# A change to a kernel

A Trainium2 kernel in raw Bass. Each change is traced through the code before it is run; then its result is given, and at the end why.

## The inputs

From the reference program:

~~~python
kernel_name = 'mk_xattn_seq_d4_seqx_r8_47b00c'
~~~

The reference program's inputs, by name, type and shape:

~~~text
x: float32 [16, 56, 256]
ctx_1024: float32 [16, 1500, 128]
pos_1xS: int32 [1, 56]
mask_BxS2_bk0: bool [16, 1500]
mask_BxS_ik0: int32 [16, 56]
L0_xattn_W_mem: float32 [256, 128]
L0_xattn_W_gate: float32 [256, 512]
L0_xattn_b_gate: float32 [256]
L0_xattn_norm_w: float32 [256]
L1_xattn_ln_q_g: float32 [256]
L1_xattn_ln_q_b: float32 [256]
L1_xattn_Wq: float32 [256, 1024]
L1_xattn_Wkv: float32 [128, 2048]
L1_xattn_Wo: float32 [1024, 256]
L1_xattn_attn_gate: float32 [1]
L1_xattn_ln_ff_g: float32 [256]
L1_xattn_ln_ff_b: float32 [256]
L1_xattn_W1: float32 [256, 1024]
L1_xattn_W2: float32 [1024, 256]
L1_xattn_ff_gate: float32 [1]
L2_xattn_ln_in_w: float32 [256]
L2_xattn_ln_post_attn_w: float32 [256]
L2_xattn_ln_post_cross_w: float32 [256]
L2_xattn_v_qkv: float32 [256, 768]
L2_xattn_l_qkv: float32 [256, 768]
L2_xattn_v_dense: float32 [256, 256]
L2_xattn_l_dense: float32 [256, 256]
L2_xattn_cq_w: float32 [256, 128]
L2_xattn_ckv_w: float32 [128, 256]
L2_xattn_cdense_w: float32 [128, 256]
L2_xattn_v_gate: float32 [256, 688]
L2_xattn_v_up: float32 [256, 688]
L2_xattn_v_down: float32 [688, 256]
L2_xattn_l_gate: float32 [256, 688]
L2_xattn_l_up: float32 [256, 688]
L2_xattn_l_down: float32 [688, 256]
L3_xattn_ln_q_g: float32 [256]
L3_xattn_ln_q_b: float32 [256]
L3_xattn_Wq: float32 [256, 1024]
L3_xattn_Wkv: float32 [128, 2048]
L3_xattn_Wo: float32 [1024, 256]
L3_xattn_attn_gate: float32 [1]
L3_xattn_ln_ff_g: float32 [256]
L3_xattn_ln_ff_b: float32 [256]
L3_xattn_W1: float32 [256, 1024]
L3_xattn_W2: float32 [1024, 256]
L3_xattn_ff_gate: float32 [1]
~~~

## The kernel

This version passes the check below. Parts that the changes do not touch are left out, as marked.

~~~python
import numpy as np
import concourse.bass as bass
from concourse import mybir
from concourse.alu_op_type import AluOpType as ALU
from contextlib import ExitStack
F32 = mybir.dt.float32
F32R = mybir.dt.float32r
BF16 = mybir.dt.bfloat16
U8 = mybir.dt.uint8
I32 = mybir.dt.int32
ACT = mybir.ActivationFunctionType
AX = mybir.AxisListType
B, S, D, C, KEYS = 16, 56, 256, 128, 1500
PAD = 64
TOKENS = B * S
# ... lines 16 to 19 left out
RT = HQ // 128
KP, KT = 125, 12
CH = 3
CHK = KEYS // CH
QUAD = 4 * S
PAIR = 2 * S
# ... lines 26 to 35 left out
HALF = B // 2
L0U = B // 2
U = B * RT
GROUPS = ((0, 2), (2, 2), (4, 3))
NG = len(GROUPS)
G = B * NG
# ... lines 42 to 52 left out
    def wait_ge(self, sem, value):
        if value > self.most.get(sem.name, 0):
            self.most[sem.name] = value
            self.e.wait_ge(sem, value)
# ... lines 57 to 71 left out
def build(nc, io, out):
    with ExitStack() as ctx:
        def sem(name):
            return ctx.enter_context(nc.semaphore(name))
        def sbuf(name, width, dt=F32, scope=ctx):
            return scope.enter_context(nc.sbuf_tensor(name, [128, width], dt))[:, :]
        psum = [ctx.enter_context(nc.psum_tensor(f"bank{i}", [128, 512], F32)) for i in range(8)]
        X = sbuf("x_nat", NT * D).rearrange("p (t d) -> p t d", t=NT)
        QO_flat = sbuf("q_and_o", B * HQ)
        QO = QO_flat.rearrange("p (b r) -> p b r", b=B)
# ... lines 82 to 114 left out
        KN_high = [sbuf(f"keys_nat_high{i}", KT * C, F32R, scope=att) for i in range(2)]
        loaded = ExitStack()
        kt_raw = [sbuf(f"ctx_T{i}", KEYS, scope=loaded) for i in range(2)]
        kn_raw = [sbuf(f"ctx_nat{i}", KT * C, scope=loaded) for i in range(2)]
        loaded.close()
        KTs = [KT_high, [sbuf(f"keys_T_low{i}", KEYS, F32R, scope=att) for i in range(2)]]
        KNs = [KN_high, [sbuf(f"keys_nat_low{i}", KT * C, F32R, scope=att) for i in range(2)]]
# ... lines 122 to 127 left out
        n_zeros = sbuf("n_zeros", CHK, BF16, scope=narrow)
# ... lines 129 to 134 left out
        CK = [sbuf(f"n_keys{i}", KEYS, scope=narrow) for i in range(2)]
        KT2 = [sbuf(f"n_ctx_T{i}", KEYS, scope=narrow) for i in (1, 0)][::-1]
        CV = [x.rearrange("p (k c) -> p k c", k=KT) for x in
              [sbuf(f"n_values{i}", KT * C, scope=narrow) for i in range(2)] + [QO_flat[:, 12672:12672 + KT * C]]]
        narrow.close()
        def w3(lo, k, n):
            return W[:, lo:lo + k * n].rearrange("p (k n) -> p k n", k=k)
# ... lines 142 to 150 left out
        w_mem = L0W[:, 0:2 * C].rearrange("p (k c) -> p k c", k=2)
# ... lines 152 to 156 left out
        kn0 = [QO_flat[:, 4 * KEYS + i * KT * C:4 * KEYS + (i + 1) * KT * C] for i in range(4)]
        at0 = 4 * KEYS + 4 * KT * C
        q0T_flat = QO_flat[:, at0:at0 + B * PAD]
        q0T = q0T_flat.rearrange("p (b q) -> p b q", b=B)
        mcT = QO_flat[:, at0 + B * PAD:at0 + B * PAD + TOKENS]
        mc_nat = A[:, 8 * TOKENS:8 * TOKENS + NT * D].rearrange("p (t d) -> p t d", t=NT)
        fused = A[:, 10 * TOKENS:10 * TOKENS + NT * D].rearrange("p (t d) -> p t d", t=NT)
        g_wq, g_wkT = w3(0, 2, INNER), w3(2048, 8, C)
# ... lines 165 to 172 left out
        wcq, wck, wcv, wcd = w3(8960, 2, C), value_w[:, 0:C], value_w[:, C:2 * C], value_w[:, 2 * C:2 * C + D]
# ... lines 174 to 176 left out
        VB = QO_flat[:, 4096:8192].rearrange("p (b j c) -> p b j c", b=B, j=8)
        KB = [QO_flat[:, at:at + 4 * HALF_ROWS].rearrange("p (b k n) -> p b k n", b=2, k=2)
              for at in (8192, 8192 + 4 * HALF_ROWS)]
        SS_flat = [QO_flat[:, at:at + 1024] for at in (11776, 12800)]
# ... lines 181 to 183 left out
        ST = [A[:, at:at + 1024].rearrange("p (j r) -> p j r", j=8) for at in (2048, 3072)]
        OT = A[:, 4096:4096 + 2 * TOKENS].rearrange("p (k n) -> p k n", k=2)
        cqT = QO_flat[:, 4 * KT * QUAD:4 * KT * QUAD + B * S]
        cxT = QO_flat[:, 4 * KT * QUAD + B * S:4 * KT * QUAD + 2 * B * S]
        HT = A.rearrange("p (x n) -> p x n", x=12)
# ... lines 189 to 223 left out
        s_n_own, s_n_sum, s_n_out, s_n_zero = sem("s_n_own"), sem("s_n_sum"), sem("s_n_out"), sem("s_n_zero")
        s_n_rrc = sem("s_n_recip_rows_out")
# ... lines 226 to 334 left out
        def bank(i):
            return psum[i % 8]
# ... lines 337 to 348 left out
        def dve_rows(e, on, n, h):
            ts = tiles_of(h)
            on.wait_ge(*n.stat[TILES[h][-1]])
            src, eps, scale = ((mean_var[:, ts, 1], 1e-5, 1.0) if n.kind == "layer"
                               else (st[:, 3, ts], 1e-6, 1.0 / D))
            e.tensor_scalar(st[:, 0, ts], src, scale, eps, ALU.mult, ALU.add).then_inc(s_row, 1)
# ... lines 355 to 374 left out
        def dve_norm_out(e, on, n, h):
            for i, dst, width, k in turned(n, h):
                on.wait_ge(*prod.made[i])
                e.tensor_scalar(dst, bank(i)[:, 0:width], vec(n.g, k), None, ALU.mult).then_inc(s_emptied_dve, 1)
# ... lines 379 to 387 left out
        def act_norm_out(e, on, n, h):
            for i, dst, width, k in turned(n, h):
                on.wait_ge(*prod.made[i])
                e.activation(dst, bank(i)[:, 0:width], ACT.Identity, scale=vec(n.g, k),
# ... lines 392 to 417 left out
        def empty(e, on, i, me, dst, src, scale):
# ... lines 419 to 421 left out
            if me == "act":
                e.activation(dst, src, ACT.Copy, scale=scale).then_inc(s_emptied_act, 1)
            else:
                e.tensor_scalar(dst, src, scale, None, ALU.mult).then_inc(s_emptied_dve, 1)
# ... lines 426 to 443 left out
        ctx_rows = io["ctx"].rearrange("b (p k) c -> b p (k c)", p=KP)
        def sp_l0_keysT(e, on):
            for b in range(B):
# ... lines 447 to 449 left out
        def act_l0_keys(e, on, u):
            for b in (2 * u, 2 * u + 1):
                if u >= 2:
                    on.wait_ge(s_pv, u - 1)
                for lo, hi in ((0, 112), (112, KP)):
                    e.dma_start(kn0[b % 4][lo:hi, :], ctx_rows[b, lo:hi, :]).then_inc(s_l0_kn[b % 4], 16)
        def pe_l0(e, on):
            for s in range(L0U + 2):
                if s < L0U:
                    for c in range(CH):
                        for n in range(2):
# ... lines 461 to 463 left out
                            x = e.matmul(psum[c][64 * n:64 * n + 64, 0:CHK], q0T_flat[:, PAD * b:PAD * b + PAD],
                                         kt0[b % 4][:, c * CHK:(c + 1) * CHK], start=True, stop=True)
                        x.then_inc(s_sc, 1)
                if s >= 2:
# ... lines 468 to 471 left out
                    for n in range(2):
                        b = 2 * u + n
                        on.wait_ge(s_l0_kn[b % 4], 32 * (b // 4 + 1))
                        for k in range(KT):
                            x = e.matmul(psum[6 + u % 2][:, PAD * n:PAD * n + PAD],
                                         kn0[b % 4][0:KP, k * C:(k + 1) * C],
                                         l0_p_T[u % 2][0:KP, k, PAD * n:PAD * n + PAD],
                                         start=(k == 0), stop=(k == KT - 1))
                    x.then_inc(s_pv, 1)
                if 1 <= s <= L0U:
                    u = s - 1
                    on.wait_ge(s_l0_norm, 2 * u + 2)
                    for c in range(CH):
# ... lines 485 to 488 left out
                        for k in range(4):
                            x = e.transpose(psum[3 + c][0:KP, 128 * k:128 * k + 128],
                                            l0_scores[u % 2][:, (4 * c + k) * KP:(4 * c + k + 1) * KP], ident)
                        x.then_inc(s_tr, 1)
            join(e, on, J["l0"])
        def l0_evacuate(e, on, u, c, done):
            on.wait_ge(s_tr, 3 * u + c + 1)
            on.wait_ge(s_pv, u - 1)
            dst = l0_p_T[u % 2][0:KP, 4 * c:4 * c + 4, 0:128]
            src = psum[3 + c][0:KP, :].rearrange("p (k r) -> p k r", k=4)
            x = e.copy(dst, src) if c < 2 else e.tensor_copy(dst, src)
# ... lines 500 to 514 left out
        def dve_l0(e, on):
            for s in range(L0U + 2):
                if s < L0U:
                    for c in range(CH):
# ... lines 519 to 521 left out
                        e.tensor_tensor_reduce(
                            out=l0_scores[s % 2][:, c * CHK:(c + 1) * CHK], in0=psum[c][:, 0:CHK],
                            in1=l0_zeros[:, c * CHK:(c + 1) * CHK], scale=1.0, scalar=-BIG,
# ... lines 525 to 528 left out
                if s >= 2:
                    u = s - 2
                    on.wait_ge(s_pv, u + 1)
                    e.tensor_copy(mcT[:, PAIR * u:PAIR * u + PAIR].rearrange("p (b q) -> p b q", b=2),
                                  psum[6 + u % 2][:, 0:128].rearrange("p (b q) -> p b q", b=2)[:, :, 0:S]
# ... lines 534 to 632 left out
        def pe_queries(e, on, g):
            norm_out(on, g.q_norm, 0)
            on.wait_ge(s_w[f"l{g.l}a"], 48)
            for kind, *at in g.order:
                if kind == "turn":
                    pe_transposes(e, on, g.q_norm, 1)
                elif kind == "q":
                    j, half = at
# ... lines 641 to 648 left out
                else:
                    j, half, hh = at
# ... lines 651 to 657 left out
        def out_queries(e, on, g, me):
            for kind, *at in g.order:
# ... lines 660 to 662 left out
                elif kind == "q":
                    j, half = at
                    i = g.q[j, half]
                    empty(e, on, i, me, tokens(qT, j, half), bank(i)[:, 0:HALF * S], DH ** -0.5)
                else:
                    j, half, hh = at
# ... lines 669 to 671 left out
        class Cross:
            def __init__(self, n):
                self.n = n
                self.u0, self.g0, self.b0 = n * U, n * G, n * B
# ... lines 676 to 711 left out
            def keysT(self, b, c):
                return s_kt, 2 * (self.n * (B - 1) * CH + (b - 1) * CH + c + 1)
            def keys(self, b, c):
                return s_kn, 2 * (self.n * (B - 1) * CH + (b - 1) * CH + c + 1)
# ... lines 716 to 730 left out
        def sp_cross(e, on, x, first):
# ... lines 732 to 735 left out
            def keys(b):
                if b >= 2:
                    on.wait_ge(*x.sums((b - 1) * NG - 1))
                for lo, hi in ((0, 112), (112, KP)):
                    e.dma_start(kn_raw[b % 2][lo:hi, :], ctx_rows[b, lo:hi, :]).then_inc(s_knl[b % 2], 16)
# ... lines 741 to 747 left out
            else:
                mask(1)
                for b in range(2, B):
                    mask(b), keysT(b), keys(b)
        def pe_cross(e, on, x):
            def scores(u):
                g, b = group_of(u), u // RT
                lo = column(u)
                on.wait_ge(*(x.q(g) if g else x.first(FIRST_Q)))
                for c in range(CH):
# ... lines 758 to 760 left out
                    cols = slice(c * CHK, (c + 1) * CHK)
                    for n, (i, j) in enumerate(((0, 0), (0, 1), (1, 0))):
                        m = e.matmul(psum[c][:, 0:CHK], QSs[i][g % 2][:, lo:lo + 128],
                                     KTs[j][b % 2][:, cols], start=(n == 0), stop=(n == 2))
                    m.then_inc(s_sc, 1)
            def sums(g, part, of):
# ... lines 767 to 769 left out
                for k in range(KT * part // of, KT * (part + 1) // of):
                    cols = slice(k * C, (k + 1) * C)
                    on.wait_ge(*(x.keys(b, k // 4) if b else x.first(FIRST_KN[k // 4])))
                    on.wait_ge(*x.low(us[-1], k // 4))
                    for n, (i, j) in enumerate(((0, 0), (0, 1), (1, 0))):
                        m = e.matmul(psum[6 + g % 2][:, cols_g], KNs[i][b % 2][0:KP, cols],
                                     PTs[j][g % 2][0:KP, k, cols_g], start=(k == 0 and n == 0),
# ... lines 777 to 779 left out
            def transposes(u):
                on.wait_ge(*x.exp(u))
                for c in range(CH):
                    if u:
                        on.wait_ge(*x.low(u - 1, c))
                    for k in range(4):
                        m = e.transpose(psum[3 + c][0:KP, 128 * k:128 * k + 128],
                                        SB[u % 2][:, (4 * c + k) * KP:(4 * c + k + 1) * KP], ident)
                    m.then_inc(s_tr, 1)
            def spread(g):
# ... lines 790 to 792 left out
                for i, u in enumerate(us):
                    on.wait_ge(*x.recip(u))
                    m = e.transpose(psum[6 + g % 2][:, 128 * i:128 * i + 128],
# ... lines 796 to 806 left out
        def act_cross(e, on, x):
            def first_high(k, dst, src, sem, value):
                on.wait_ge(sem, value)
                e.copy(dst, src).then_inc(s_fh, 1)
            def keysT(c):
                cols = slice(c * CHK, (c + 1) * CHK)
# ... lines 813 to 816 left out
            for c in range(CH):
                cols = slice(4 * c * C, 4 * (c + 1) * C)
                first_high(FIRST_KN[c], KNs[0][0][0:KP, cols], kn_raw[0][0:KP, cols],
                           *x.keys_loaded(0))
            for s in range(U + 1):
                u = s - 1
                if u >= 0:
                    g = group_of(u)
                    lo = column(u)
                    if g >= 2:
                        on.wait_ge(*x.sums(g - 2))
                    for c in range(CH):
                        on.wait_ge(*x.transposed(u, c))
                        e.copy(PTs[0][g % 2][0:KP, 4 * c:4 * c + 4, lo:lo + 128],
                               psum[3 + c][0:KP, :].rearrange("p (k r) -> p k r", k=4)).then_inc(s_eh, 1)
                    if units_of(g)[-1] == u:
# ... lines 833 to 836 left out
                        e.copy(inverse[g % 2][:, 0:n], psum[6 + g % 2][:, 0:n]).then_inc(s_in, 1)
# ... lines 838 to 841 left out
        def dve_cross(e, on, x):
            def first_low(k, dst, src, high):
                on.wait_ge(*x.first_high(k))
                e.tensor_tensor(dst, src, high.bitcast(F32), ALU.subtract).then_inc(s_fl, 1)
            def keysT(c):
                cols = slice(c * CHK, (c + 1) * CHK)
# ... lines 848 to 851 left out
            for c in range(CH):
                cols = slice(4 * c * C, 4 * (c + 1) * C)
                first_low(FIRST_KN[c], KNs[1][0][0:KP, cols], kn_raw[0][0:KP, cols],
                          KNs[0][0][0:KP, cols])
            def maxima(u):
# ... lines 857 to 862 left out
                for c in range(CH):
                    on.wait_ge(*x.scores(u, c))
                    e.tensor_tensor_reduce(
                        out=SB[u % 2][:, c * CHK:(c + 1) * CHK], in0=psum[c][:, 0:CHK],
                        in1=mb[:, c * CHK:(c + 1) * CHK], scale=1.0, scalar=-BIG,
# ... lines 868 to 870 left out
            def o_out(g):
                us, b = units_of(g), g // NG
                lo, n = 128 * (us[0] % RT), 128 * len(us)
                acc = psum[6 + g % 2]
                on.wait_ge(*x.sums(g))
                on.wait_ge(*x.inverse(g))
                e.tensor_tensor(QO[:, b, lo:lo + n], acc[:, 0:n], inverse[g % 2][:, 0:n], ALU.mult).then_inc(s_ov, 1)
            for s in range(U + 4):
# ... lines 879 to 889 left out
                if 0 <= u < U:
                    g = group_of(u)
                    lo = column(u)
                    for c in range(CH):
                        high = PTs[0][g % 2][0:KP, 4 * c:4 * c + 4, lo:lo + 128]
                        low = PTs[1][g % 2][0:KP, 4 * c:4 * c + 4, lo:lo + 128]
                        on.wait_ge(*x.high(u, c))
                        e.tensor_tensor(low, psum[3 + c][0:KP, :].rearrange("p (k r) -> p k r", k=4),
                                        high.bitcast(F32), ALU.subtract).then_inc(s_el, 1)
        def pool_cross(e, on, x):
            def cut(high, low, src, sem, value, moving=False):
                if moving:
                    e.tensor_copy(high, src).then_inc(sem, 1)
                else:
                    e.tensor_scalar(high, src, 1.0, 1.0, ALU.mult, ALU.mult).then_inc(sem, 1)
                on.wait_ge(sem, value - 1)
                e.tensor_tensor(low, src, high.bitcast(F32), ALU.subtract).then_inc(sem, 1)
            def keysT(b, c):
                cols = slice(c * CHK, (c + 1) * CHK)
# ... lines 909 to 913 left out
            def keys(b, c):
                cols = slice(4 * c * C, 4 * (c + 1) * C)
# ... lines 916 to 918 left out
                cut(KNs[0][b % 2][0:KP, cols], KNs[1][b % 2][0:KP, cols], kn_raw[b % 2][0:KP, cols],
                    *x.keys(b, c))
            def q(g):
                us = units_of(g)
                lo, n = 128 * (us[0] % RT), 128 * len(us)
                if g >= 2:
                    on.wait_ge(*x.scores(units_of(g - 2)[-1], 2))
                cut(QSs[0][g % 2][:, 0:n], QSs[1][g % 2][:, 0:n], QO[:, g // NG, lo:lo + n], *x.q(g), moving=True)
# ... lines 927 to 932 left out
            for s in range(U):
# ... lines 934 to 936 left out
                if b + 1 < B:
                    if 0 < j <= CH:
                        keysT(b + 1, j - 1)
                    elif j > CH:
# ... lines 941 to 1042 left out
        def sp_l2a(e, on):
# ... lines 1044 to 1046 left out
            e.dma_start(value_w[:, 0:2 * C], io["L2_ckv_w"]).then_inc(w, 16)
            e.dma_start(wcd, io["L2_cdense_w"]).then_inc(w, 16)
        def dve_flags(e, on, i):
# ... lines 1050 to 1057 left out
            e.tensor_scalar(onehot[0:S, :].rearrange("p (b q) -> p b q", b=B),
                            posf[0:S, :].rearrange("p (o q) -> p o q", o=1).to_broadcast([S, B, S]),
# ... lines 1060 to 1077 left out
        PAIRS = B // 2
        FRONT = NT + 4
        def front_bank(k):
            return psum[(in_norm.parts[0][0, 0] + k) % 8]
        F_DENSE, F_QK, F_TURN, F_VAL, F_SCORES, F_WEIGHTS = 0, 1, 2, 3, 4, 6
        def pe_front(e, on):
# ... lines 1084 to 1093 left out
            def values(p):
                on.wait_ge(s_sco, p - 2)
                on.wait_ge(s_val_out, 4 * p)
                for b in range(2):
                    at = PAIR * p + S * b
                    for k in range(4):
                        wv = wqkv[:, k, 2 * D:3 * D].rearrange("p (j h c) -> p h j c", h=2, c=HD2)
                        for hh in range(2):
                            x = e.matmul(front_bank(F_VAL)[64 * hh:64 * hh + S, 128 * b:128 * b + 128],
                                         XT[:, k, at:at + S], wv[:, hh], start=(k == 0), stop=(k == 3))
# ... lines 1104 to 1111 left out
            def scores(p):
# ... lines 1113 to 1117 left out
                for k in range(2):
                    for b in range(2):
                        at = PAIR * p + S * b
                        x = e.matmul(front_bank(F_SCORES + k)[64 * b:64 * b + 64, 0:HALF_ROWS],
                                     QKT[:, k, at:at + 64], KB[p % 2][:, b, k, :], start=True, stop=True)
# ... lines 1123 to 1130 left out
            def sums(p):
# ... lines 1132 to 1134 left out
                for b in range(2):
                    for j in range(8):
                        at = 64 * (2 * (j // 4) + b)
                        x = e.matmul(front_bank(F_VAL)[32 * (j % 4):32 * (j % 4) + 32, at:at + S],
# ... lines 1139 to 1225 left out
        def dve_front(e, on):
            on.wait_ge(s_back, 4)
            qk = front_bank(F_QK)[:, :].rearrange("p (h c) -> p h c", c=HD2)
            def turn_table(t, lo, n):
                return rope[:, t, lo:lo + n].rearrange("p (o c) -> p o c", o=1).to_broadcast([128, 32, n])
            def rotate(t):
                on.wait_ge(s_qk, t + 1)
                on.wait_ge(s_turned, t - 1)
                e.tensor_tensor(rotA[t % 2].rearrange("p (h c) -> p h c", c=HD2), qk, turn_table(t, 0, HD2),
                                ALU.mult).then_inc(s_rot, 1)
                for d in range(2):
                    e.tensor_tensor(
                        rotB[t % 2].rearrange("p (h c) -> p h c", c=HD2)[:, :, 8 * d:8 * d + 8],
                        qk[:, :, 8 - 8 * d:16 - 8 * d],
                        turn_table(t, HD2 + 8 * d, 8),
                        ALU.mult).then_inc(s_rot, 1)
            def shift(t):
                rows = SS[t % 2][:, :, 0:S]
                on.wait_ge(s_ssc, t + 1)
                on.wait_ge(s_stp, t - 1)
                for k in range(2):
                    e.tensor_tensor(
                        SS[t % 2][:, 8 * k:8 * k + 8, 0:S],
                        front_bank(F_SCORES + k)[:, 0:HALF_ROWS].rearrange("p (h q) -> p h q", h=8),
                        causal.rearrange("p (o q) -> p o q", o=1).to_broadcast([128, 8, S]),
                        ALU.add).then_inc(s_s1, 1)
                on.wait_ge(s_s1, 4 * t + 2)
                e.tensor_reduce(self_st[:, t % 2, 0, :], rows, AX.X, ALU.max).then_inc(s_s1, 1)
                on.wait_ge(s_s1, 4 * t + 3)
                e.tensor_tensor(rows, rows, self_spread(self_st[:, t % 2, 0, :]), ALU.subtract).then_inc(s_s1, 1)
            def normalise(t):
                rows = SS[t % 2][:, :, 0:S]
                on.wait_ge(s_se, t + 1)
                e.tensor_reduce(self_st[:, t % 2, 1, :], rows, AX.X, ALU.add).then_inc(s_s2, 1)
                on.wait_ge(s_s2, 3 * t + 1)
                e.reciprocal(self_st[:, t % 2, 2, :], self_st[:, t % 2, 1, :]).then_inc(s_s2, 1)
                on.wait_ge(s_s2, 3 * t + 2)
                e.tensor_tensor(rows, rows, self_spread(self_st[:, t % 2, 2, :]), ALU.mult).then_inc(s_s2, 1)
            def residual(t):
                on.wait_ge(s_den, t + 1)
                for m in range(2):
                    on.wait_ge(s_res, 2 * t + m)
                    e.scalar_tensor_tensor(X[:, t, :], front_bank(F_DENSE)[:, D * m:D * m + D], expert[:, m, t:t + 1],
                                           X[:, t, :], ALU.mult, ALU.add).then_inc(s_res, 1)
                on.wait_ge(s_res, 2 * t + 2)
                dve_stats(e, on, cross_norm, t)
            for s in range(FRONT):
                if 2 <= s < PAIRS + 2:
                    normalise(s - 2)
                if s < NT:
                    rotate(s)
                if s == 0:
                    dve_norm_out(e, on, in_norm, 1)
                if 1 <= s <= PAIRS:
                    shift(s - 1)
                if s == PAIRS + 1:
                    dve_rows(e, on, cross_norm, 0)
                    dve_norm_out(e, on, cross_norm, 0)
                if s >= 4:
                    residual(s - 4)
            dve_rows(e, on, cross_norm, 1)
            for half, i in enumerate(cq_prod):
                if half:
                    dve_norm_out(e, on, cross_norm, 1)
                empty(e, on, i, "dve", cqT[:, HALF * S * half:HALF * S * (half + 1)], bank(i)[:, 0:HALF * S],
                      CHD ** -0.5)
            join(e, on, J["l2q"])
        def pool_front(e, on):
            for s in range(PAIRS + 1):
                if s:
                    p = s - 1
                    on.wait_ge(s_turned_out, min(p + 1, NT))
                    on.wait_ge(s_ssc, p - 1)
                    for k in range(2):
                        for b in range(2):
                            at = PAIR * p + S * b
                            e.tensor_tensor(
                                KB[p % 2][:, b, k, :].rearrange("p (h q) -> p h q", h=8),
                                QKT[:, 2 + k, at:at + S].rearrange("p (o q) -> p o q", o=1).to_broadcast([128, 8, S]),
                                head16.rearrange("p (h o) -> p h o", o=1).to_broadcast([128, 8, S]),
                                ALU.mult).then_inc(s_sq, 1)
                if s < NT:
                    on.wait_ge(s_rot, 3 * s + 3)
                    e.tensor_tensor(rotA[s % 2], rotA[s % 2], rotB[s % 2], ALU.add).then_inc(s_rot_sum, 1)
            join(e, on, J["l2q"])
# ... lines 1311 to 1317 stand in the diff
            return s_n_sc, 4 * s + r + 1
        def n_maximum(s, r):
            return s_n_mx, 4 * s + r + 1
        def n_exp(quad, r):
            return s_n_ex, 4 * quad + r + 1
        def n_filled(quad, t):
            return s_n_tr, 12 * quad + t + 1
        def n_fill_out(quad, t):
            return (s_n_pd, 3 * quad + t // 4 + 1) if t % 4 == 3 else (s_n_pa, 9 * quad + t - t // 4 + 1)
        def n_fills(on, quad, upto):
            last = [t for t in range(upto + 1) if t % 4 == 3]
            if last:
                on.wait_ge(*n_fill_out(quad, last[-1]))
            on.wait_ge(*n_fill_out(quad, upto - 1 if upto % 4 == 3 else upto))
        def n_unit(quad, r):
            return n_scores[(4 * quad + r) % 10]
        def n_fills_of(s):
            return (s - 4) // 3, range(4 * ((s - 4) % 3), 4 * ((s - 4) % 3) + 4)
        def n_sums_of(s):
            return ((s - 10) // 6, 4 * ((s - 10) % 6)) if s >= 10 and (s - 10) % 6 < 3 else (B, 0)
        def n_products_of(s):
            b, j = s // 6 + 1, s % 6
            return [(b, 2 * j - 2), (b, 2 * j - 1)] if 1 <= j <= 3 and b < B else []
        def sp_narrow(e, on):
            for b in range(B):
                if b == 1:
                    on.wait_ge(s_join, ENGINES * J["l2q"])
                if b >= 2:
                    on.wait_ge(s_n_prod, 6 * (b - 1))
# ... lines 1347 to 1363 stand in the diff
                b, hh, c = s // 6, s % 6 // 3, s % 3
                on.wait_ge(s_n_q, b + 1)
                on.wait_ge(*n_prod_out(b, c))
                for r in range(4):
                    if s:
                        on.wait_ge(*n_maximum(s - 1, r))
                    else:
                        on.wait_ge(*n_prod_out(0, r))
                    rows = slice(32 * r, 32 * r + 32)
                    e.matmul(psum[r][0:PAIR, 0:CHK], n_q[b % 2][rows, PAIR * hh:PAIR * hh + PAIR],
                             CK[b % 2][rows, c * CHK:(c + 1) * CHK], start=True, stop=True).then_inc(s_n_sc, 1)
            def fill(quad, t):
                r, x = t // 3, t % 3
                on.wait_ge(*n_exp(quad, r))
                ahead = 12 * quad + t - 2
                if ahead >= 0:
                    on.wait_ge(*n_fill_out(ahead // 12, ahead % 12))
                else:
                    on.wait_ge(*n_prod_out(0, 4 + t))
                for k in range(4):
                    at = (4 * x + k) * KP
                    m = e.transpose(psum[4 + t % 2][0:KP, PAIR * k:PAIR * k + PAIR],
                                    n_unit(quad, r)[0:PAIR, at:at + KP], ident[0:PAIR, 0:PAIR])
                m.then_inc(s_n_tr, 1)
            def sums(b, lo):
# ... lines 1389 to 1395 stand in the diff
                        m = e.matmul(psum[6][32 * r:32 * r + 32, 0:QUAD], CV[b % 3][0:KP, k, 32 * r:32 * r + 32],
                                     n_p_T[b % 2][0:KP, r, k, :], start=(k == 0), stop=(k == KT - 1))
                if lo + 2 == KT:
# ... lines 1399 to 1405 stand in the diff
                on.wait_ge(s_n_rtc, b + 1)
                for i in range(2):
                    m = e.matmul(psum[7][:, 384:384 + S], pick[0:8, i, :], n_rcT[0:8, i * S:i * S + S],
                                 start=(i == 0), stop=(i == 1))
                m.then_inc(s_n_rr, 1)
            on.wait_ge(s_w["l2a"], 48)
            for i in range(6):
                product(0, i)
            for s in range(SLOTS + 7):
                quad, ts = n_fills_of(s)
                made, (b, lo) = n_products_of(s), n_sums_of(s)
                if s < SLOTS:
                    scores(s)
                for half in range(2):
                    if 0 <= quad < QUADS:
                        fill(quad, ts[2 * half])
                        fill(quad, ts[2 * half + 1])
                    if made:
                        product(*made[half])
                    if b < B:
                        sums(b, lo + 2 * half)
                if 10 <= s and (s - 10) % 6 == 0 and b < B:
                    recip_T(b)
# ... lines 1429 to 1445 stand in the diff
                e.tensor_copy(dst, src).then_inc(s_n_prod_dve, 1)
        def n_fill(e, on, quad, t):
            b, hh, r, x = quad // 2, quad % 2, t // 3, t % 3
            on.wait_ge(*n_filled(quad, t))
            if b >= 2:
                on.wait_ge(s_n_pv, b - 1)
            dst = n_p_T[b % 2][0:KP, r, 4 * x:4 * x + 4, PAIR * hh:PAIR * hh + PAIR]
            src = psum[4 + t % 2][0:KP, 0:4 * PAIR].rearrange("p (k n) -> p k n", k=4)
            if t % 4 == 3:
                e.tensor_copy(dst, src).then_inc(s_n_pd, 1)
            else:
                e.copy(dst, src).then_inc(s_n_pa, 1)
        def act_narrow(e, on):
            def exp(quad, r):
                on.wait_ge(s_n_nx, quad + 1)
                if quad >= 2:
                    on.wait_ge(s_n_rc, quad - 1)
                unit = n_unit(quad, r)[0:PAIR]
                e.activation(unit, unit, ACT.Exp, bias=n_st[0:PAIR, quad % 2, r, 3:4],
                             accum_out=n_st[0:PAIR, quad % 2, r, 4:5]).then_inc(s_n_ex, 1)
            for i in (1, 3, 5):
                n_product_out(e, on, 0, i)
            for s in range(SLOTS + 7):
                done = s // 3 - 1
                quad, ts = n_fills_of(s)
                if 0 <= done < QUADS:
                    exp(done, (0, 2, 3)[s % 3])
                if 0 <= quad < QUADS:
                    for t in ts[0:3]:
                        n_fill(e, on, quad, t)
                if 0 <= done < QUADS and s % 3 == 0:
                    exp(done, 1)
                for b, i in n_products_of(s)[1:]:
                    n_product_out(e, on, b, i)
                b, lo = n_sums_of(s)
                if b < B and lo == 0:
                    on.wait_ge(s_n_rt, b + 1)
                    on.wait_ge(s_n_rr, b)
                    e.copy(n_rcT[0:8, :], psum[7][0:8, 0:PAIR]).then_inc(s_n_rtc, 1)
        def dve_narrow(e, on):
            def maxima(s):
                quad, c = s // 3, s % 3
                for r in range(4):
                    on.wait_ge(*n_scored(s, r))
                    n = 4 * quad + r - 10
                    if n >= 0:
                        on.wait_ge(*n_filled(n // 4, 3 * (n % 4) + 2))
                    if quad >= 2:
                        on.wait_ge(*n_exp(quad - 2, 3))
                    e.tensor_tensor_reduce(
                        out=n_unit(quad, r)[0:PAIR, c * CHK:(c + 1) * CHK], in0=psum[r][0:PAIR, 0:CHK],
                        in1=n_zeros[0:PAIR, :], scale=1.0, scalar=-BIG, op0=ALU.add, op1=ALU.max,
                        accum_out=n_st[0:PAIR, quad % 2, r, c:c + 1]).then_inc(s_n_mx, 1)
                if c == 2:
                    on.wait_ge(*n_maximum(s, 3))
                    e.tensor_reduce(n_st[0:PAIR, quad % 2, :, 3], n_st[0:PAIR, quad % 2, :, 0:3], AX.X, ALU.max,
                                    negate=True).then_inc(s_n_nx, 1)
            def recip(quad):
                b, hh = quad // 2, quad % 2
                on.wait_ge(*n_exp(quad, 3))
                if b >= 2:
                    on.wait_ge(s_n_rt, b - 1)
                e.reciprocal(n_rc[0:PAIR, b % 2, 4 * hh:4 * hh + 4], n_st[0:PAIR, quad % 2, :, 4]).then_inc(s_n_rc, 1)
            def output(b):
                on.wait_ge(s_n_pv, b + 1)
                own = n_own.rearrange("p (h q) -> p h q", h=4)
                e.tensor_tensor(own, psum[6][:, 0:QUAD].rearrange("p (h q) -> p h q", h=4),
                                head4.rearrange("p (h o) -> p h o", o=1).to_broadcast([128, 4, S]),
                                ALU.mult).then_inc(s_n_own, 1)
                on.wait_ge(s_n_own, b + 1)
                e.tensor_reduce(n_sum, n_own.rearrange("p (h q) -> p q h", h=4), AX.X, ALU.add).then_inc(s_n_sum, 1)
                on.wait_ge(s_n_sum, b + 1)
                e.tensor_tensor(cxT[:, S * b:S * b + S], n_rows, n_sum, ALU.mult).then_inc(s_n_out, 1)
            on.wait_ge(s_n_zero, 1)
            for i in (0, 2, 4):
                n_product_out(e, on, 0, i)
            for s in range(SLOTS + 7):
# ... lines 1523 to 1528 stand in the diff
                    n_product_out(e, on, b, i)
                if 0 <= quad < QUADS:
                    n_fill(e, on, quad, ts[3])
                b, lo = n_sums_of(s)
                if b < B and lo == 8:
# ... lines 1534 to 1541 stand in the diff
            for b in range(B):
                if b >= 2:
                    on.wait_ge(*n_scored(6 * (b - 1) - 1, 3))
                e.tensor_tensor(
                    n_q[b % 2].rearrange("p (h q) -> p h q", h=4),
                    cqT[:, S * b:S * b + S].rearrange("p (o q) -> p o q", o=1).to_broadcast([128, 4, S]),
                    head4.rearrange("p (h o) -> p h o", o=1).to_broadcast([128, 4, S]), ALU.mult).then_inc(s_n_q, 1)
        def sp_l2b(e, on):
            on.wait_ge(s_join, ENGINES * J["l2"])
            w = s_w["l2b"]
            for m, x in enumerate("vl"):
                for n, name in enumerate(("gate", "up")):
                    at = 4 * m + 2 * n
                    e.dma_start(wgu[:, at:at + 2, :],
                                io[f"L2_{x}_{name}"].rearrange("(k p) n -> p k n", p=128)).then_inc(w, 16)
                e.dma_start(wdown[:, 6 * m:6 * m + 5, :],
                            io[f"L2_{x}_down"][0:640, :].rearrange("(k p) n -> p k n", p=128)).then_inc(w, 16)
                e.dma_start(wdown[0:II - 640, 6 * m + 5, :], io[f"L2_{x}_down"][640:II, :]).then_inc(w, 16)
        def pe_l2post(e, on):
            for t, i in enumerate(cd_prod):
                bank_free(on, i)
                e.matmul(bank(i)[:, 0:D], cxT[:, 128 * t:128 * t + 128], wcd, start=True,
                         stop=True).then_inc(s_made, 1)
            pe_transposes(e, on, post_norm, 0)
        def act_l2post(e, on):
            for h in range(2):
                act_masked_rows(e, on, post_norm, h)
        def dve_l2post(e, on):
            for h in range(2):
                dve_residual(e, on, cd_prod, None, post_norm, TILES[h])
                dve_rows(e, on, post_norm, h)
            dve_norm_out(e, on, post_norm, 0)
        def pe_mlp(e, on):
            norm_out(on, post_norm, 0)
            on.wait_ge(s_w["l2b"], 128)
            for kind, *at in gu_order:
                if kind == "turn":
                    pe_transposes(e, on, post_norm, 1)
                    continue
                m, n, half = at
                i0, rows = IT[n]
                if half:
                    norm_out(on, post_norm, 1)
                for a, name in enumerate(("gate", "up")):
                    i = gu_prod[name, m, n, half]
                    bank_free(on, i)
                    for k in range(2):
                        x = e.matmul(bank(i)[0:rows, 0:HALF * S], wgu[:, 4 * m + 2 * a + k, i0:i0 + rows],
                                     tokens(XT, 2 * m + k, half), start=(k == 0), stop=(k == 1))
                    x.then_inc(s_made, 1)
            last = len(IT) - 1
            for t, i in enumerate(dn_prod):
                if t == NT - 1:
                    pe_transposes(e, on, g3.q_norm, 0)
                for half in halves(t):
                    on.wait_ge(*prod.emptied[gu_prod["up", 1, last, half]])
                bank_free(on, i)
                for m in range(2):
                    for n, (_, rows) in enumerate(IT):
                        x = e.matmul(bank(i)[:, 0:D], HT[0:rows, 6 * m + n, 128 * t:128 * t + 128],
                                     wdown[0:rows, 6 * m + n, :], start=(m == 0 and n == 0),
                                     stop=(m == 1 and n == last))
                x.then_inc(s_made, 1)
        def act_mlp(e, on):
            for kind, *at in gu_order:
                if kind == "gu":
                    m, n, half = at
                    rows = IT[n][1]
                    i = gu_prod["gate", m, n, half]
                    on.wait_ge(*prod.made[i])
                    e.activation(tokens(HT[0:rows], 6 * m + n, half), bank(i)[0:rows, 0:HALF * S],
                                 ACT.Silu).then_inc(s_emptied_act, 1)
            act_root(e, on, g3.q_norm.var, 0)
            act_norm_out(e, on, g3.q_norm, 0)
            act_root(e, on, g3.q_norm.var, 1)
        def dve_mlp(e, on):
            for kind, *at in gu_order:
                if kind == "turn":
                    dve_norm_out(e, on, post_norm, 1)
                    continue
                m, n, half = at
                rows = IT[n][1]
                i = gu_prod["up", m, n, half]
                dst = tokens(HT[0:rows], 6 * m + n, half)
                on.wait_ge(*prod.made[i])
                on.wait_ge(*prod.emptied[gu_prod["gate", m, n, half]])
                e.tensor_tensor(dst, bank(i)[0:rows, 0:HALF * S], dst, ALU.mult).then_inc(s_emptied_dve, 1)
# ... lines 1629 to 1743 left out
def kernel(**inputs):
# ... lines 1745 to 1747 left out
    key_order = np.arange(KEYS).reshape(KP, KT).T.reshape(-1)
    types = np.zeros((B, S, 2), np.int32)
# ... lines 1750 to 1795 left out
    return np.ascontiguousarray(o.swapaxes(0, 1).reshape(B, S, D))
~~~

## The check

Each version is built for the chip and then run in the instruction-level simulator with its race detector on. The run must end, and the outputs must be finite and agree with the reference within bounds. A version can fail by a data race, a semaphore race, a deadlock, NaN or inf, wrong values, a read of memory that it has not written, or a refusal by the build. The simulator fills memory that was never written with NaN and refuses most reads of bytes that still belong to an earlier tile. The race detector takes semaphore waits and drains, with what follows from them, as order. Queue order serves between TensorE's matmuls and transposes, except in the row-tile case below; on another engine it does not order a compute instruction's write after an earlier compute instruction's read, whatever the distance. It also counts as data races, when nothing orders them, two engines on one PSUM bank and 32-partition quadrant, reads included; two matmuls from different row tiles of one tiling mode into one bank and quadrant; and two Pool instructions in which different Q7 cores both read or both write the same 16 partitions, the cores being counted from each operand's start partition. A wait on an engine's compute instruction covers its earlier compute instructions. Most reads of SBUF or PSUM bytes last written under another tensor's name are refused, padding included.

## Change 1, to the kernel above

~~~diff
--- before.py
+++ after.py
@@ -1311,7 +1311,7 @@
         SLOTS = 6 * B
         QUADS = 2 * B
         def n_prod_bank(b, i):
-            return psum[i] if b == 0 else psum[7]
+            return psum[i] if b == 0 else psum[7 - i % 2]
         def n_prod_out(b, i):
             return (s_n_prod_act, 3 * b + i // 2 + 1) if i % 2 else (s_n_prod_dve, 3 * b + i // 2 + 1)
         def n_scored(s, r):
@@ -1347,17 +1347,22 @@
                 e.dma_start(KT2[b % 2], io["ctxT"][b]).then_inc(s_n_ctx[b % 2], 16)
         def pe_narrow(e, on):
             def product(b, i):
-                bank7 = n_prod_bank(b, i)
+                at_bank = n_prod_bank(b, i)
                 on.wait_ge(s_n_ctx[b % 2], 16 * (b // 2 + 1))
-                if b >= 1:
-                    on.wait_ge(*(n_prod_out(b, i - 1) if i else n_prod_out(b - 1, 5)))
-                    on.wait_ge(s_n_rrc, b - 2)
+                if b >= 1 and i >= 2:
+                    on.wait_ge(*n_prod_out(b, i - 2))
+                elif b >= 2:
+                    on.wait_ge(*n_prod_out(b - 1, 4 + i))
+                    if i == 0:
+                        on.wait_ge(s_n_rrc, b - 2)
+                    else:
+                        on.wait_ge(s_n_own, b - 1)
                 if i < 3:
-                    m = e.matmul(bank7[:, 0:CHK], wck, KT2[b % 2][:, i * CHK:(i + 1) * CHK], start=True, stop=True)
+                    m = e.matmul(at_bank[:, 0:CHK], wck, KT2[b % 2][:, i * CHK:(i + 1) * CHK], start=True, stop=True)
                 else:
                     for k in range(4):
                         at = (4 * (i - 3) + k) * KP
-                        m = e.matmul(bank7[0:KP, C * k:C * k + C], KT2[b % 2][:, at:at + KP], wcv,
+                        m = e.matmul(at_bank[0:KP, C * k:C * k + C], KT2[b % 2][:, at:at + KP], wcv,
                                      start=True, stop=True)
                 m.then_inc(s_n_prod, 1)
             def scores(s):
@@ -1389,7 +1394,8 @@
                 n_fills(on, 2 * b, 11)
                 n_fills(on, 2 * b + 1, 11)
                 on.wait_ge(*n_prod_out(b, 3 + lo // 4))
-                if b and lo == 0:
+                if lo == 0:
+                    on.wait_ge(*n_prod_out(min(b + 2, B - 1), 5))
                     on.wait_ge(s_n_own, b)
                 for k in range(lo, lo + 2):
                     for r in range(4):
@@ -1399,7 +1405,7 @@
                     m.then_inc(s_n_pv, 1)
             def recip_T(b):
                 on.wait_ge(s_n_rc, 2 * b + 2)
-                on.wait_ge(*n_prod_out(min(b + 2, B - 1), 5))
+                on.wait_ge(*n_prod_out(min(b + 2, B - 1), 4))
                 e.transpose(psum[7][0:8, 0:PAIR], n_rc[0:PAIR, b % 2, :],
                             ident[0:PAIR, 0:PAIR]).then_inc(s_n_rt, 1)
             def recip_rows(b):
@@ -1429,17 +1435,17 @@
                 if 10 <= s and (s - 10) % 6 == 1 and b < B:
                     recip_rows(b)
         def n_product_out(e, on, b, i):
-            bank7 = n_prod_bank(b, i)
+            at_bank = n_prod_bank(b, i)
             on.wait_ge(s_n_prod, 6 * b + i + 1)
             if i < 3:
                 if b >= 2:
                     on.wait_ge(*n_scored(6 * (b - 1) - 1, 3))
-                dst, src = CK[b % 2][:, i * CHK:(i + 1) * CHK], bank7[:, 0:CHK]
+                dst, src = CK[b % 2][:, i * CHK:(i + 1) * CHK], at_bank[:, 0:CHK]
             else:
                 if b >= 3:
                     on.wait_ge(s_n_pv, b - 2)
                 dst = CV[b % 3][0:KP, 4 * (i - 3):4 * (i - 2), :]
-                src = bank7[0:KP, :].rearrange("p (k c) -> p k c", k=4)
+                src = at_bank[0:KP, :].rearrange("p (k c) -> p k c", k=4)
             if i % 2:
                 e.copy(dst, src).then_inc(s_n_prod_act, 1)
             else:
@@ -1523,6 +1529,8 @@
                 quad, ts = n_fills_of(s)
                 if s % 3 == 0 and 0 <= s // 3 - 2 < QUADS:
                     recip(s // 3 - 2)
+                if s >= 13 and (s - 13) % 6 == 0:
+                    output((s - 13) // 6)
                 if s < SLOTS:
                     maxima(s)
                 for b, i in n_products_of(s)[0:1]:
@@ -1534,8 +1542,6 @@
                     on.wait_ge(s_n_rr, b + 1)
                     on.wait_ge(s_n_out, b)
                     e.tensor_copy(n_rows, psum[7][:, 384:384 + S]).then_inc(s_n_rrc, 1)
-                if s >= 13 and (s - 13) % 6 == 0:
-                    output((s - 13) // 6)
             output(B - 1)
         def pool_narrow(e, on):
             e.memset(n_zeros, 0.0).then_inc(s_n_zero, 1)
~~~

### Trace

1. Hunks in order.
 - `n_prod_bank`: for b >= 1 the product bank goes from psum[7] to `psum[7 - i % 2]`, so even i uses bank 7 and odd i bank 6.
 - `product`: the waits become `n_prod_out(b, i - 2)` for i >= 2. For b >= 2 and i < 2 they are `n_prod_out(b - 1, 4 + i)` plus `s_n_rrc` >= b-2 (i == 0) or `s_n_own` >= b-1 (i == 1). The bank name is changed.
 - `sums`: at lo == 0 there is a new wait on `n_prod_out(min(b + 2, B - 1), 5)`, and the `s_n_own` >= b wait now has no `b` guard.
 - `recip_T`: it waits for product output 4 instead of 5.
 - `n_product_out`: rename only.
 - `dve_narrow`: `output((s - 13) // 6)` moves from the end of slot s to before `maxima(s)`.

2. Timetable. B=16, SLOTS=96, QUADS=32.
 - `n_products_of(s)`: b = s//6+1 and j = s%6 in 1..3, so products of b sit at s = 6b-5, 6b-4, 6b-3. That is b=1 at s=1,2,3; b=2 at s=7,8,9; b=15 at s=85,86,87.
 - `n_sums_of(s)`: sums of b sit at s = 6b+10, +11, +12. That is b=0 at 10,11,12; b=1 at 16,17,18; b=15 at 100,101,102.
 - PE runs `recip_T(b)` at 6b+10 and `recip_rows(b)` at 6b+11. DVE runs `output(b)` at 6b+13, with `output(B - 1)` after the loop.
 - On the TensorE queue, sums(b) therefore lie between products of b+2 and products of b+3.

3. First use of banks 6 and 7. Product (1,0) and (1,1) at s=1 now take neither branch, since `b >= 1 and i >= 2` and `b >= 2` are both false. Could an earlier phase still be reading those banks? Each product waits on `s_n_ctx[b % 2]`, here `s_n_ctx[1]` >= 16. That load is issued by sp_narrow only after `on.wait_ge(s_join, ENGINES * J["l2q"])` at b == 1. Every engine's join therefore precedes product (1,0), and the missing wait is covered.

4. Within a batch. Product (1,2) to bank 7 waits `n_prod_out(1, 0)`, which is `s_n_prod_dve` >= 4. Product (1,3) to bank 6 waits `n_prod_out(1, 1)`, which is `s_n_prod_act` >= 4. Even i is drained by DVE and odd i by ACT, so each bank has one drainer and each refill waits for its last drain. Products 4 and 5 follow the same pattern.

5. Bank 7 across batches. Product (b,0) waits `n_prod_out(b - 1, 4)` and `s_n_rrc` >= b-2. The last reciprocal rows ahead of it on PE are those of batch b-3, at s = 6b-7. Their copy by DVE at slot 6(b-3)+12 brings `s_n_rrc` to b-2. That count matches, and for b=2 it is 0. `recip_rows` itself waits `s_n_rtc`, so ACT's read of the transposed reciprocals is also behind it. `recip_T(b)` needs only bank 7 drained, and output 4 of b+2 is its last product there.

6. Bank 6 across batches. Product (b,1) waits `n_prod_out(b - 1, 5)` and `on.wait_ge(s_n_own, b - 1)`. Which output does the count b-1 stand for? `output(b)` does one `.then_inc(s_n_own, 1)` followed by `on.wait_ge(s_n_own, b + 1)`, so after output(x) the value is x+1. A value of b-1 therefore means output(b-2). The sums that precede product (b,1) in the queue are those of b-3, whose output gives only b-2.

7. Run b=2. At s=7, `made` is [(2,0),(2,1)].
 - half 0: product (2,0) waits `s_n_prod_dve` >= 6 and `s_n_rrc` >= 0, and both can be met.
 - half 1: product (2,1) waits `s_n_ctx[0]` >= 32, `s_n_prod_act` >= 6, and then `s_n_own` >= 1.
 The wrapper skips a wait only if `value > self.most.get(sem.name, 0)` is false. Nothing earlier on PE has waited on `s_n_own`, so 1 > 0 and the wait is emitted.

8. Who can raise `s_n_own` to 1? The printed incrementer is the first tensor_tensor of output(0) on DVE, behind `on.wait_ge(s_n_pv, b + 1)`, i.e. `s_n_pv` >= 1. `s_n_pv` is raised in `sums` under `if lo + 2 == KT`, so at lo = 10. For b=0 that is half 1 of s=12, with lo=8+2. That instruction is on the PE queue five slots after the blocked product (2,1).
 - PE at s=7 waits for DVE's output(0).
 - DVE's output(0) waits for PE's sums(0) at s=12.
 The Trainium skill says matmuls start and complete in program order, with only weight loads pulled ahead, so the later sums cannot overtake. The cycle is closed.

9. Can the moved `output` help? It sits at DVE slot 13 whether before or after `maxima(13)`, and it needs `s_n_pv` >= 1 either way. Moving it does not break the cycle. DVE meanwhile stops in the slots that need `n_scored` for s >= 8, since PE never issues scores(8). ACT stops at `s_n_prod` >= 14 for output (2,1).

10. Remaining places. In `sums`, the wait for output 5 of b+2 at s=6b+10 is for products issued by s=6b+9, ahead on PE, and ACT drains output 5. For b=14,15 the min gives batch 15, already issued at s=87. `s_n_own` >= b there means output(b-1) at DVE slot 6b+7, whose sums were issued by s=6b+6, so that count is sound. It also confirms the meaning used in step 6. Operands keep their legal shapes: 500 fp32 columns or 4*128 = 512 fit in one bank.

11. Anything failing before s=7? Up to there only batch 1's products use banks 6 and 7, with each refill behind its drain (steps 3 and 4). No race is seen before the stall. The elided semaphore setup is not needed, because the printed increments and waits form the loop.

12. Weighing: the cycle PE product (2,1) -> `s_n_own` -> output(0) -> `s_n_pv` -> PE sums(0) is met on every schedule, as the wait is one count too high. The forecast is that PE stalls at s=7 and the run never ends.

Verdict before the run: it deadlocks (chance of passing: 2 in 100).

### Result

The version deadlocked.

~~~text
DeadlockException: Deadlock detected!
simulate(): machine quiescent with 64 timeline(s) still parked — deadlock:
  core 0 I-1041: parked on SemWait { wait: SyncWait { sync_type: semaphore, id: 186, ant_name: Some("s_n_scores"), wait_mode: sem_ge_imm, wait_value: Some(48), wait_reg: None }, receive_overhead_ns: 35 }
  core 0 I-12265: parked on SemWait { wait: SyncWait { sync_type: semaphore, id: 198, ant_name: Some("s_n_own"), wait_mode: sem_ge_imm, wait_value: Some(1), wait_reg: None }, receive_overhead_ns: 29 }
[cut]
~~~

## Trying a fix

Steps 6 to 8 found this: the parked `s_n_own` wait for 1 is PE's at product (2,1), while the `s_n_scores` wait for 48 is Pool's, `n_scored(11, 3)`, downstream. The last sums ahead belong to batch b-3, so the wait must count b-2.

~~~diff
--- before.py
+++ after.py
@@ -1357,5 +1357,5 @@
                         on.wait_ge(s_n_rrc, b - 2)
                     else:
-                        on.wait_ge(s_n_own, b - 1)
+                        on.wait_ge(s_n_own, b - 2)
                 if i < 3:
                     m = e.matmul(at_bank[:, 0:CHK], wck, KT2[b % 2][:, i * CHK:(i + 1) * CHK], start=True, stop=True)
~~~

Product (2,1) then needs no output, and product (3,1) at s=13 needs output(0), whose sums end at s=12 and which DVE reaches before `maxima(13)`. The count b-2 still covers the last DVE read of bank 6 before each refill. The risk is a hidden race on bank 7 after batch 15, where recip_T(14) relies on the `s_n_rc` wait to cover the earlier DVE copy; that order appears sound. A pass is likely. Chance of passing: 93 in 100.

The patched version passed the check.

The run confirms that with the count b-2 the program ends, with outputs in bounds and no race reported; the patched version was not run on a chip. The patch cures the fault and gives up nothing: alternate product banks and the early `output` stay. "The last sums ahead belong to batch b-3" holds from b = 3; at b = 2 no sums are ahead. No other printed place needs mending, and the other hunks were not tested alone.

## Why change 1 failed

The deciding rule is the code's counts plus the Trainium skill's TensorE page: matmuls start and complete in program order. Before the change, every product after batch 0 used bank 7, so bank 6 held only sums, guarded by their own wait on `s_n_own`. The hang-debugging page names unsatisfiable waits as a cause of hangs, so a chip would hang too (not run).

The trace in hindsight. The forecast was right. Steps 6 to 8 decided it, and they hold: value b-1 stands for `output(b - 2)`, whose sums are queued at s = 6b-2 to 6b, after product (b, 1) at s = 6b-5. The first result settles step 7's claim that the wait is emitted rather than skipped, and step 12's "one count too high" agrees with the repair. The patched version supports, in the simulator only, the closures of steps 3 to 5 and 10 on banks 6 and 7.

To carry over. When a product moves into a PSUM bank shared with an accumulation in a software-pipelined loop, list the instructions in that engine's queue order, and check that the semaphore value awaited stands for a batch whose producing matmuls are already ahead in the queue.
